# A change to a kernel

A Trainium2 kernel in raw Bass. Each change is traced through the code before it is run; then its result is given, and at the end why.

## The inputs

The reference program's inputs, by name, type and shape:

~~~text
x: float32 [4, 256, 256]
ctx_512: float32 [4, 256, 64]
g_xattn: float32 [1]
g_ffn: float32 [1]
L0_xattn_W0: float32 [8, 64, 32]
L0_xattn_a_self0: float32 [8, 32]
L0_xattn_a_neigh0: float32 [8, 32]
L0_xattn_b0: float32 [8, 32]
L0_xattn_W1: float32 [8, 256, 32]
L0_xattn_a_self1: float32 [8, 32]
L0_xattn_a_neigh1: float32 [8, 32]
L0_xattn_b1: float32 [8, 32]
L0_ffn_Wg1: float32 [8, 256]
L0_ffn_Wg2: float32 [8, 8]
L0_ffn_Wup: float32 [8, 128, 256]
L0_ffn_bup: float32 [8, 128]
L0_ffn_Wdown: float32 [8, 256, 128]
L0_ffn_bdown: float32 [8, 256]
~~~

## The kernel

This version passes the check below. Parts that the changes do not touch are left out, as marked.

~~~python
from contextlib import ExitStack
import numpy as np
import concourse.bass as bass
from concourse import mybir
ALU = mybir.AluOpType
ACT = mybir.ActivationFunctionType
AX = mybir.AxisListType
F32 = mybir.dt.float32
F32R = mybir.dt.float32r
BF16 = mybir.dt.bfloat16
I32 = mybir.dt.int32
U32 = mybir.dt.uint32
P = 128
B, N, D = 4, 256, 256
FIN = 64
H, FO = 8, 32
E, HE = 8, 128
T = B * N
NT = T // P
C = N // P
STEPS = B * E
WARM_MMS = 12
FILL_MMS = 2
PICK_LAG = 8
DOWN_LAG = PICK_LAG + 3
# ... lines 26 to 44 stand in the diff
EPS = 1e-5
MASK = 1e10
LRELU = 0.2
PK_B0, PK_GATE, PK_BUP, PK_WG1, PK_WG2 = 0, 2, 4, 12, 28
PK = PK_WG2 + E * E
def build(nc, x, ctx_t, w0, small, w1, bias_2, b0_r, b1_r, wup, wdown, bdown_2, check_w, avec, out):
    with ExitStack() as stack:
        def sb(name, shape, dt=F32):
            return stack.enter_context(nc.sbuf_tensor(name, shape, dt))
        def sem(name):
            return stack.enter_context(nc.semaphore(name))
# ... lines 56 to 81 left out
        expert_no = sb("expert_no", [P, E])
# ... lines 83 to 95 left out
        xa = sb("xa", [P, NT, D])
# ... lines 97 to 114 left out
        rstd = sb("rstd", [P, NT])
        shift = sb("shift", [P, NT])
        xn = sb("xn", [P, NT, D])
        xt_hi, xt_lo = sb("xt_hi", [P, B, C, N], F32R), sb("xt_lo", [P, B, C, N], F32R)
        gate_in = sb("gate_in", [P, NT, E])
        gate_h = sb("gate_h", [P, NT, E])
        gate_prod = sb("gate_prod", [P, C, E, E])
        logits = sb("logits", [P, NT, E])
        ltop = sb("ltop", [P, NT, 8])
        lidx = sb("lidx", [P, NT, 8], U32)
# ... lines 125 to 132 stand in the diff
        score_parts = sb("score_parts", [P, NT, 4, 32])
        score_t = sb("score_t", [P, B, N], F32R)
        score_rows = sb("score_rows", [P, B - FIRST_SPREAD, N])
        score_bc = sb("score_bc", [P, B - FIRST_SPREAD, E, N])
        score_hbm = {b: nc.dram_tensor(f"score_hbm{b}", [1, E * N], F32) for b in range(FIRST_SPREAD, B)}
        act_sb = sb("act_sb", [P, SILU_SLOTS, N])
        hid = sb("hid", [P, 2, N])
        hid_hi, hid_lo = sb("hid_hi", [P, HID_SLOTS, N], F32R), sb("hid_lo", [P, HID_SLOTS, N], F32R)
        out_sb = sb("out_sb", [P, NT, D])
        pick_f = out_sb[:, 0:E * P // D, :].rearrange("k a (b n) -> k (a b) n", n=P)
# ... lines 143 to 148 left out
        mask, a01_bc, a23_bc, b_bc = slots(xn[:])
# ... lines 150 to 166 left out
        x_in = [sem(f"x_in{b}") for b in range(B)]
        ctx_ld, ctx2_ld, w0_ld, small_ld, w1_ld, bias_ld, wup_ld, wdown_ld, bdown_ld, check_ld = (
            sem(n) for n in ("ctx_ld", "ctx2_ld", "w0_ld", "small_ld", "w1_ld", "bias_ld", "wup_ld", "wdown_ld", "bdown_ld", "check_ld"))
        warm_rdy, warm_mm = sem("warm_rdy"), sem("warm_mm")
        raw_zero, ident_bf_rdy, ident_rdy, pick_raw, pick_rdy, consts_rdy, ones_r_rdy, gates_rdy, bias_zero, bdown_zero, score_zero, ctx_ones = (
            sem(n) for n in ("raw_zero", "ident_bf_rdy", "ident_rdy", "pick_raw", "pick_rdy", "consts_rdy", "ones_r_rdy",
                             "gates_rdy", "bias_zero", "bdown_zero", "score_zero", "ctx_ones"))
        wup_hi_rdy, wup_lo_rdy, wup_lo3_rdy = sem("wup_hi_rdy"), sem("wup_lo_rdy"), sem("wup_lo3_rdy")
        wdown_hi_rdy, wdown_lo_rdy, bdown_hi_rdy, bdown_rdy, wg1_hi_rdy, wg1_lo_rdy, bias_hi_rdy, bias_rdy = (
            sem(n) for n in ("wdown_hi_rdy", "wdown_lo_rdy", "bdown_hi_rdy", "bdown_rdy", "wg1_hi_rdy", "wg1_lo_rdy",
                             "bias_hi_rdy", "bias_rdy"))
        top_rdy, onehot_rdy, onehot2_rdy, turn_mm, onehot_t_rdy, twice_mm, source0_rdy, source_rdy, leader_rdy = (
            sem(n) for n in ("top_rdy", "onehot_rdy", "onehot2_rdy", "turn_mm", "onehot_t_rdy", "twice_mm",
                             "source0_rdy", "source_rdy", "leader_rdy"))
        leader_st, leader2_ld, z_st, rows_ld = ({b: sem(f"{n}{b}") for b in range(FIRST_PICKED, B)}
                                                for n in ("leader_st", "leader2_ld", "z_st", "rows_ld"))
        feat0_mm, neg0_rdy, exp0_rdy, h1_rdy = (sem(n) for n in ("feat0_mm", "neg0_rdy", "exp0_rdy", "h1_rdy"))
        feat1_mm, neg1_rdy, exp1_rdy, z_rdy, gather_mm, xa_rdy = (
            sem(n) for n in ("feat1_mm", "neg1_rdy", "exp1_rdy", "z_rdy", "gather_mm", "xa_rdy"))
        peaks_part, peaks_rdy, peaks_mm, peak_max_rdy, peak_diag_rdy, peaks_all_mm, peaks_all_rdy = (
            sem(n) for n in ("peaks_part", "peaks_rdy", "peaks_mm", "peak_max_rdy", "peak_diag_rdy", "peaks_all_mm",
                             "peaks_all_rdy"))
        check_step, xsq_rdy, flag_step, good_rdy, good_mm, flag_rdy = (
            sem(n) for n in ("check_step", "xsq_rdy", "flag_step", "good_rdy", "good_mm", "flag_rdy"))
        stat_rdy, mv_rdy, veps_rdy, rstd_rdy, shift_rdy, xn_rdy, xn2_rdy, xt_mm, xt_hi_rdy, xt_lo_rdy = (
            sem(n) for n in ("stat_rdy", "mv_rdy", "veps_rdy", "rstd_rdy", "shift_rdy", "xn_rdy", "xn2_rdy", "xt_mm",
                             "xt_hi_rdy", "xt_lo_rdy"))
# ... lines 194 to 200 stand in the diff
                             "stored"))
        g_bc_ld, g_graph_ld, g_stat, g_mv, g_vec, g_sqrt, g_feat_mm, g_feat, g_diag, g_row_mm, g_max, g_exp = (
            sem(n) for n in ("g_bc_ld", "g_graph_ld", "g_stat", "g_mv", "g_vec", "g_sqrt", "g_feat_mm", "g_feat", "g_diag",
                             "g_row_mm", "g_max", "g_exp"))
        g_alpha, g_alpha_mm, g_alpha_t, g_out_mm, g_z, g_neg, g_zexp, g_h, g_h_mm, g_h_t, g_xa = (
            sem(n) for n in ("g_alpha", "g_alpha_mm", "g_alpha_t", "g_out_mm", "g_z", "g_neg", "g_zexp", "g_h", "g_h_mm",
                             "g_h_t", "g_xa"))
        block = stack.enter_context(nc.Block())
        VEC_HEAD = 5
# ... lines 210 to 216 stand in the diff
            return slice(C * b, C * b + C)
        def act_out(n):
            return act_sb[:, n % SILU_SLOTS, :]
        def score_marks(run, b):
            return 2 * (run * B + b + 1) + run * (B - FIRST_SPREAD) + max(0, b + 1 - FIRST_SPREAD)
        def down_sums(b, t):
            return bank[:, XT, 0:D] if (b, t) == (B - 1, 1) else bank[:, DOWN[b % 2], t * D:(t + 1) * D]
        def turned_bank():
            return bank[:, TURN, 0:N].bitcast(BF16).rearrange("p (c n) -> p c n", c=C)
        def up_bank(n):
# ... lines 227 to 240 left out
        def _(sp):
# ... lines 242 to 269 left out
            def score_out(run, b):
                k = b - FIRST_SPREAD
                sp.wait_ge(score_rows_rdy, run * (B - FIRST_SPREAD) + k + 1)
# ... lines 273 to 275 left out
                sp.dma_start(score_bc[:, k, :, :].rearrange("p e n -> p (e n)"),
                             score_hbm[b][:].broadcast_to([P, E * N])).then_inc(score_bc_ld[b], 16)
# ... lines 278 to 288 left out
            def general():
                sp.dma_start(b_bc[:, 0, :], b0_r.broadcast_to([P, H * FO])).then_inc(g_bc_ld, 16)
                sp.dma_start(b_bc[:, 1, :], b1_r.broadcast_to([P, H * FO])).then_inc(g_bc_ld, 16)
                for k in range(4):
                    sp.dma_start(a_bc[k][:, 0, :], avec[k].rearrange("h o -> (h o)").rearrange("(a n) -> a n", a=1)
                                 .broadcast_to([P, H * FO])).then_inc(g_bc_ld, 16)
# ... lines 295 to 301 left out
        def row_power(pool, run, b):
            nb = run * B + b
            pool.wait_ge(veps_rdy, 2 * nb + 2)
            nc.gpsimd.tensor_tensor(rstd[:, pair(b)], veps[:, pair(b)], powers[:, 0:C], ALU.pow).then_inc(rstd_rdy, 1)
            pool.wait_ge(rstd_rdy, nb + 1)
            nc.gpsimd.tensor_tensor(shift[:, pair(b)], nmean[:, pair(b)], rstd[:, pair(b)], ALU.mult).then_inc(shift_rdy, 1)
        def scores(pool, run, b):
            nb = run * B + b
            r = pair(b)
            done = [(run * (B - 1) + b - 1) * SCORE_STEPS]
            last = done[0] + SCORE_STEPS
            def link(ins, chained=True):
                done[0] += 1
# ... lines 315 to 330 stand in the diff
            if nb == 1:
                pool.wait_ge(score_zero, 1)
            if b >= FIRST_SPREAD:
                nc.gpsimd.tensor_copy(score_parts[:, r, ROW_PART, 0:E], score[:, r, :]).then_inc(score_rdy, 1)
            hi, whole = (v.rearrange("p t (a e) -> p t a e", a=1).broadcast_to([P, C, 2, E])
                         for v in (score_hi[:, r, :].bitcast(F32), score[:, r, :]))
            nc.gpsimd.tensor_copy(score_parts[:, r, 0:2, 0:E], hi).then_inc(score_rdy, 1)
            nc.gpsimd.tensor_tensor(score_parts[:, r, 0:2, E:2 * E], whole, hi,
                                    ALU.subtract).then_inc(score_rdy, 1)
            assert done[0] == last
        @block.gpsimd
        def _(pool):
# ... lines 343 to 356 left out
            nc.gpsimd.iota(expert_no[:], pattern=[[1, E]], base=0, channel_multiplier=0,
# ... lines 358 to 362 left out
            def rows_onehot(b):
                for t in range(C * b, C * b + C):
                    pool.wait_ge(top_rdy, t + 1)
                    nc.gpsimd.tensor_scalar(onehot[:, t, :], x_sb[:, t, :], top[:, t, 0:1], None,
                                            ALU.is_equal).then_inc(onehot2_rdy, 1)
# ... lines 368 to 394 left out
            row_power(pool, 0, 0)
# ... lines 396 to 400 left out
            row_power(pool, 0, 1)
            fetch(2)
            fetch(3)
            row_power(pool, 0, 2)
            scores(pool, 0, 1)
            done = [0]
            def link(ins):
                done[0] += 1
                ins.then_inc(check_step, 1)
                pool.wait_ge(check_step, done[0])
            def tt(o, a, b, op):
                link(nc.gpsimd.tensor_tensor(o, a, b, op))
            def ts(o, a, *rest):
                link(nc.gpsimd.tensor_scalar(o, a, *rest))
            def check_bound():
# ... lines 416 to 418 left out
                tt(feat0, cmax, c0, ALU.mult)
                tt(a0, as0, an0, ALU.add)
                tt(a1, as1, an1, ALU.add)
                tt(l1, feat0, b0max, ALU.add)
                ts(l1, l1, 1.0, None, ALU.max)
                tt(l1, l1, c1, ALU.mult)
                tt(l1, l1, a1, ALU.mult)
                tt(l0, feat0, a0, ALU.mult)
                tt(total, l0, l1, ALU.add)
                ts(margin, total, 3.0 / MASK, 200.0 / MASK + 2e-6, ALU.mult, ALU.add)
            def check_rows():
                pool.wait_ge(xsq_rdy, NT)
                ts(rms[:], xsq[:], 1.0 / D, EPS, ALU.mult, ALU.add)
                tt(rms[:], rms[:], powers[:, NT:2 * NT], ALU.pow)
                tt(lead[:], top[:, :, 0], top[:, :, 1], ALU.subtract)
                ts(size[:], top[:, :, 0], -1.0, 0.0, ALU.mult, ALU.max)
                ts(good[:], top[:, :, 0], 0.0, None, ALU.max)
                tt(size[:], size[:], good[:], ALU.add)
                tt(size[:], size[:], rms[:], ALU.add)
                ts(size[:], size[:], 2e-6, None, ALU.mult)
            def check_lead():
                ts(need[:], rms[:], bound[:, 6:7], None, ALU.mult)
# ... lines 441 to 448 stand in the diff
            check_lead()
            def general():
                for b in range(B):
                    row_power(pool, 1, b)
                for b in range(1, B):
                    scores(pool, 1, b)
            on_general(pool, general)
# ... lines 456 to 466 stand in the diff
        def act_diff(act, run, b):
            act.wait_ge(ldiff_rdy, run * B + b + 1)
            nc.scalar.activation(lth[:, pair(b)], ldiff[:, pair(b)], ACT.Tanh, scale=0.5).then_inc(lth_rdy, 1)
        def act_scores(act, run, b):
            act.wait_ge(score_mm, run * B + b + 1)
            if b >= FIRST_SPREAD:
                nc.scalar.copy(score_rows[ROW_AT:ROW_AT + E, b - FIRST_SPREAD, :],
                               bank[ROW_AT:ROW_AT + E, ROUTE, 0:N]).then_inc(score_rows_rdy, 1)
            nc.scalar.copy(score_t[:, b, :], bank[:, ROUTE, 0:N]).then_inc(score_t_rdy, 1)
        def act_silu(act, run, k):
            n = run * STEPS + k
# ... lines 478 to 480 left out
            nc.scalar.activation(act_out(n), bank[:, up_bank(n), 0:N], ACT.Silu,
                                 bias=bup_sb[:, k % E:k % E + 1]).then_inc(silu_rdy, 1)
        def act_hid(act, run, k):
            n = run * STEPS + k
            act.wait_ge(hid_rdy, n + 1)
            if n >= HID_SLOTS:
                act.wait_ge(down_mm, n - HID_SLOTS + 1)
            nc.scalar.copy(hid_hi[:, n % HID_SLOTS, :], hid[:, n % 2, :]).then_inc(hid_hi_rdy, 1)
        def act_experts(act, run, extra):
# ... lines 490 to 503 stand in the diff
                    act_scores(act, run, SCORE_AT[i])
                for step in extra.get(i, ()):
                    step()
                if run == 0 and i in SQUARE_STEPS:
                    t = SQUARE_STEPS.index(i)
                    nc.scalar.activation(out_sq(t), x_sb[:, t, :], ACT.Square, accum_out=xsq[:, t:t + 1]).then_inc(xsq_rdy, 1)
        def out_sq(t):
            return h1[:, t // 2, t % 2, :]
        @block.scalar
        def _(act):
# ... lines 514 to 525 left out
            def minus0(b):
                act.wait_ge(feat0_mm, b + 1)
                nc.scalar.activation(elu_exp[:, b, :, :], both(FEAT0[b]), ACT.Relu, scale=-1.0).then_inc(neg0_rdy, 1)
            def exp0(b):
                act.wait_ge(neg0_rdy, b + 1)
                nc.scalar.activation(elu_exp[:, b, :, :], elu_exp[:, b, :, :], ACT.Exp, scale=-1.0).then_inc(exp0_rdy, 1)
            def minus1(b):
                act.wait_ge(feat1_mm, b + 1)
                nc.scalar.activation(elu_exp[:, b, :, :], both(FEAT1[b]), ACT.Relu, scale=-1.0).then_inc(neg1_rdy, 1)
            def exp1(b):
                act.wait_ge(neg1_rdy, b + 1)
                nc.scalar.activation(elu_exp[:, b, :, :], elu_exp[:, b, :, :], ACT.Exp, scale=-1.0).then_inc(exp1_rdy, 1)
# ... lines 538 to 557 left out
            wup_part(1)
            wup_part(2)
            wup_part(3)
            source_copy(1)
            minus1(1)
            exp1(1)
            minus1(2)
            act_xt(act, 0, 0)
            exp1(2)
            minus1(3)
# ... lines 568 to 574 stand in the diff
                    nc.scalar.activation(grstd[:], gve[:], ACT.Sqrt).then_inc(g_sqrt, 1)
                    for l in range(2):
                        act.wait_ge(g_feat_mm, b * 2 + (l + 1))
                        nc.scalar.copy(feat, bank[:, 0, :]).then_inc(g_feat, 1)
                        with act.Fori(0, H) as h:
                            turn = b * (2 * H) + h + (l * H + 1)
                            act.wait_ge(g_max, turn)
                            for c in range(C):
                                nc.scalar.activation(pr[:, c, :], sc2[:, c, :], ACT.Exp, bias=nmax[:, c:c + 1],
                                                     accum_out=psum_p[:, c:c + 1]).then_inc(g_exp, 1)
                            act.wait_ge(g_alpha_mm, turn)
                            nc.scalar.copy(alpha_t, bank[:, 2, :]).then_inc(g_alpha_t, 1)
                        act.wait_ge(g_z, b * 2 + (l + 1))
                        nc.scalar.activation(gneg, gz, ACT.Relu, scale=-1.0).then_inc(g_neg, 1)
                        act.wait_ge(g_neg, b * 2 + (l + 1))
                        nc.scalar.activation(gexp, gneg, ACT.Exp, scale=-1.0).then_inc(g_zexp, 1)
                        if l == 0:
                            act.wait_ge(g_h_mm, b + 1)
# ... lines 593 to 599 stand in the diff
            nb = run * B + b
            if nb == 0:
                pe.wait_ge(ident_rdy, 1)
                pe.wait_ge(source_rdy, 1)
            else:
                pe.wait_ge(xt_lo_rdy, nb)
                pe.wait_ge(gate_in_rdy, nb)
            if b == 0:
                pe.wait_ge(xn_rdy, C * (run + 1))
            else:
                pe.wait_ge(xn2_rdy, run * (NT - C) + C * b)
            for c in range(C):
                for t in range(C):
                    mm = nc.tensor.transpose(both(XT)[:, c, t * P:(t + 1) * P], xn[:, C * b + t, c * P:(c + 1) * P], ident[:])
            mm.then_inc(xt_mm, 1)
        def pe_gate(pe, run, b):
            nb = run * B + b
            if nb == 0:
                pe.wait_ge(wg1_lo_rdy, 1)
            pe.wait_ge(xt_lo_rdy, nb + 1)
# ... lines 620 to 626 left out
        def pe_score(pe, run, b):
            nb = run * B + b
            pe.wait_ge(score_rdy, score_marks(run, b))
            if nb >= 1:
                pe.wait_ge(score_t_rdy, nb)
# ... lines 632 to 647 left out
        def pe_up(pe, run, k):
            n = run * STEPS + k
# ... lines 650 to 674 left out
        def pe_pick(pe, run, k):
            n = run * STEPS + k
# ... lines 677 to 686 left out
        def pe_down(pe, run, k):
            n = run * STEPS + k
            b, e = k // E, k % E
            nb = run * B + b
# ... lines 691 to 694 left out
            if e == 0 and nb < 2:
                pe.wait_ge(z_rdy, B - nb)
            if e == 0 and nb >= 2:
                pe.wait_ge(out_rdy, (nb - 1) * C)
# ... lines 699 to 702 left out
            for t in range(C):
# ... lines 704 to 712 left out
                if k == STEPS - 1 and t == 0:
                    mm.then_inc(first_half_mm, 1)
            mm.then_inc(down_mm, 1)
        def pe_experts(pe, run, extra):
            for i in range(SLOTS):
                if i < STEPS:
                    pe_up(pe, run, i)
                if PICK_LAG <= i < PICKED + PICK_LAG:
                    pe_pick(pe, run, i - PICK_LAG)
                for step in extra.get(i, ()):
                    step()
                if i in GATE_AT:
                    pe_gate(pe, run, GATE_AT[i])
                if i >= DOWN_LAG:
                    pe_down(pe, run, i - DOWN_LAG)
                if i in XT_AT:
# ... lines 729 to 737 stand in the diff
        @block.tensor
        def _(pe):
            def turn(b):
                if b == 0:
                    pe.wait_ge(ident_bf_rdy, 1)
                else:
                    pe.wait_ge(onehot_t_rdy, b)
                if b == 0:
                    pe.wait_ge(onehot_rdy, C)
                else:
# ... lines 748 to 877 left out
        def dve_stats(dve, run, b):
            for t in range(C * b, C * b + C):
                if run == 0:
                    dve.wait_ge(xa_rdy, t + 1)
                nc.vector.bn_stats(stat[:, t, :], xa[:, t, :]).then_inc(stat_rdy, 1)
        def dve_aggr(dve, run, b):
            for t in range(C * b, C * b + C):
                dve.wait_ge(stat_rdy, NT * run + t + 1)
                nc.vector.bn_aggr(mv[:, t, :], stat[:, t, :]).then_inc(mv_rdy, 1)
            dve.wait_ge(mv_rdy, C * (run * B + b + 1))
            nc.vector.tensor_scalar(veps[:, pair(b)], mv[:, pair(b), 1], EPS, None, ALU.add).then_inc(veps_rdy, 1)
            nc.vector.tensor_scalar(nmean[:, pair(b)], mv[:, pair(b), 0], -1.0, None, ALU.mult).then_inc(veps_rdy, 1)
        def dve_norm(dve, run):
            dve.wait_ge(rstd_rdy, run * B + 1)
            for t in range(C):
                nc.vector.tensor_scalar(xn[:, t, :], xa[:, t, :], mv[:, t, 0:1], rstd[:, t:t + 1],
                                        ALU.subtract, ALU.mult).then_inc(xn_rdy, 1)
# ... lines 895 to 897 left out
        def dve_gate_sum(dve, run, b):
            dve.wait_ge(gate_mm, run * B + b + 1)
            nc.vector.tensor_reduce(gate_in[:, pair(b), :],
                                    bank[:, XT, 0:C * 2 * E].rearrange("p (t k e) -> p t e k", t=C, k=2),
                                    AX.X, ALU.add).then_inc(gate_in_rdy, 1)
        def dve_logits(dve, run, b):
            nb = run * B + b
            r = pair(b)
            done = [nb * LOGIT_STEPS]
            def link(ins, chained=True):
                done[0] += 1
                ins.then_inc(logit_step, 1)
                if chained:
                    dve.wait_ge(logit_step, done[0])
            dve.wait_ge(gate_h_rdy, nb + 1)
            link(nc.vector.tensor_tensor(gate_prod[:],
                                         gate_h[:, r, :].rearrange("p t (a k) -> p t a k", a=1).broadcast_to([P, C, E, E]),
                                         wg2_sb.rearrange("p (a e) k -> p a e k", a=1).broadcast_to([P, C, E, E]), ALU.mult))
            link(nc.vector.tensor_reduce(logits[:, r, :], gate_prod[:], AX.X, ALU.add))
            for t in range(C * b, C * b + C):
                link(nc.vector.max(ltop[:, t, :], logits[:, t, :]), t == C * b + C - 1)
# ... lines 919 to 924 stand in the diff
            done = [run * FIRST_STEPS]
            def link(ins, chained=True):
                done[0] += 1
                ins.then_inc(first_step, 1)
                if chained:
                    dve.wait_ge(first_step, done[0])
            dve.wait_ge(lidx_rdy, C * (run * B + 1))
            link(nc.vector.tensor_copy(lidx_f[:, r, 0:2], lidx[:, r, 0:2]))
            link(nc.vector.tensor_tensor(same[:],
                                         expert_no[:].rearrange("p (t a e) -> p t a e", t=1, a=1).broadcast_to([P, C, 2, E]),
                                         lidx_f[:, r, 0:2].rearrange("p t (k a) -> p t k a", a=1).broadcast_to([P, C, 2, E]),
                                         ALU.is_equal), False)
            dve.wait_ge(lth_rdy, run * B + 1)
            link(nc.vector.tensor_scalar(prob0[:, :, 0], lth[:, r], 0.5, 0.5, ALU.mult, ALU.add), False)
            link(nc.vector.tensor_scalar(prob0[:, :, 1], lth[:, r], -0.5, 0.5, ALU.mult, ALU.add))
            link(nc.vector.tensor_tensor(hit0[:], same[:],
                                         prob0[:].rearrange("p t (k a) -> p t k a", a=1).broadcast_to([P, C, 2, E]), ALU.mult))
            link(nc.vector.tensor_tensor(score[:, r, :], hit0[:, :, 0, :], hit0[:, :, 1, :], ALU.add))
            link(nc.vector.tensor_copy(score_hi[:, r, :], score[:, r, :]))
# ... lines 944 to 947 left out
            hi, whole = (v.rearrange("p t (a e) -> p t a e", a=1).broadcast_to([P, C, 2, E])
                         for v in (score_hi[:, r, :].bitcast(F32), score[:, r, :]))
# ... lines 950 to 953 left out
        def dve_weigh(dve, run, k):
            n = run * STEPS + k
# ... lines 956 to 965 left out
            nc.vector.tensor_tensor(hid[:, n % 2, :], act_out(n), weight, ALU.mult).then_inc(hid_rdy, 1)
        def dve_weigh_lo(dve, run, k):
            n = run * STEPS + k
# ... lines 969 to 973 left out
        def dve_finish(dve, run, b):
# ... lines 975 to 980 left out
            for t in range(C):
                if (b, t) == (B - 1, 1):
                    dve.wait_ge(down_mm, (run + 1) * STEPS)
                nc.vector.scalar_tensor_tensor(out=out_sb[:, C * b + t, :], in0=down_sums(b, t),
                                               scalar=gates[:, 1:2], in1=xa[:, C * b + t, :],
                                               op0=ALU.mult, op1=ALU.add).then_inc(out_rdy, 1)
        def dve_experts(dve, run, extra):
            for i in range(STEPS + PICK_LAG + 1):
                if PICK_LAG <= i < STEPS + PICK_LAG:
# ... lines 990 to 995 stand in the diff
                    step()
                if i in FINISH_AT:
# ... lines 998 to 1005 stand in the diff
            nc.vector.memset(warm_in[:].bitcast(F32), 1.0).then_inc(warm_rdy, 1)
            nc.vector.memset(ctx_sb[FIN:P, :], 1.0).then_inc(ctx_ones, 1)
            nc.vector.memset(bias_sb[:], 0.0).then_inc(bias_zero, 1)
            nc.vector.memset(ones_r[:].bitcast(F32), 1.0).then_inc(ones_r_rdy, 1)
            nc.vector.memset(bdown_sb[:], 0.0).then_inc(bdown_zero, 1)
            nc.vector.memset(score_parts[:], 0.0).then_inc(score_zero, 1)
            nc.vector.memset(peaks[:], 0.0).then_inc(peaks_part, 1)
            def rows_top(b):
                dve.wait_ge(x_in[b], 16)
                for t in range(C * b, C * b + C):
                    nc.vector.max(top[:, t, :], x_sb[:, t, :]).then_inc(top_rdy, 1)
            def rows_onehot(b):
                for t in range(C * b, C * b + C):
                    dve.wait_ge(top_rdy, t + 1)
                    nc.vector.tensor_scalar(onehot[:, t, :], x_sb[:, t, :], top[:, t, 0:1], None,
                                            ALU.is_equal).then_inc(onehot_rdy, 1)
# ... lines 1022 to 1025 left out
            def elu0(b):
                dve.wait_ge(exp0_rdy, b + 1)
                nc.vector.scalar_tensor_tensor(out=h1[:, b, :, :], in0=elu_exp[:, b, :, :], scalar=-1.0,
                                               in1=both(FEAT0[b]), op0=ALU.add, op1=ALU.max).then_inc(h1_rdy, 1)
            def elu1(b):
                dve.wait_ge(exp1_rdy, b + 1)
                nc.vector.scalar_tensor_tensor(out=elu_exp[:, b, :, :], in0=elu_exp[:, b, :, :], scalar=-1.0,
                                               in1=both(FEAT1[b]), op0=ALU.add, op1=ALU.max).then_inc(z_rdy, 1)
# ... lines 1034 to 1038 left out
            def wdown_part(q):
                _, es = quarter(q)
                if q == 0:
                    dve.wait_ge(wdown_ld, 16)
                    dve.wait_ge(wdown_hi_rdy, 16)
                nc.vector.tensor_tensor(wdown_lo[:, es, :], wdown_sb[:, es, :], wdown_hi[:, es, :].bitcast(F32),
                                        ALU.subtract).then_inc(wdown_lo_rdy, 1)
            def gated(b):
                if b == 0:
                    dve.wait_ge(gates_rdy, 1)
                if b > 0:
                    if b < FIRST_PICKED:
                        dve.wait_ge(gather_mm, C + b)
                    else:
                        dve.wait_ge(rows_ld[b], 16 * C)
                    nc.vector.scalar_tensor_tensor(out=xa[:, pair(b), :], in0=both(GATHER[b][0]) if b < FIRST_PICKED else rows[:, b, :, :],
                                                   scalar=gates[:, 0:1], in1=x_sb[:, pair(b), :], op0=ALU.mult, op1=ALU.add).then_inc(xa_rdy, C)
                    return
                for t in range(C):
                    dve.wait_ge(gather_mm, t + 1)
                    nc.vector.scalar_tensor_tensor(out=xa[:, C * b + t, :], in0=bank[:, GATHER[b][t], t * D:(t + 1) * D],
                                                   scalar=gates[:, 0:1], in1=x_sb[:, C * b + t, :],
                                                   op0=ALU.mult, op1=ALU.add).then_inc(xa_rdy, 1)
# ... lines 1062 to 1082 left out
            gated(0)
            dve_stats(dve, 0, 0)
            dve_aggr(dve, 0, 0)
# ... lines 1086 to 1091 left out
            gated(1)
            dve_stats(dve, 0, 1)
            dve_gate_sum(dve, 0, 0)
            dve_aggr(dve, 0, 1)
# ... lines 1096 to 1098 left out
            def check_ctx():
                dve.wait_ge(peaks_part, 1)
                nc.vector.tensor_reduce(peaks[0:FIN, 0:1], ctx_sb[0:FIN, :], AX.X, ALU.max, apply_absolute_value=True).then_inc(peaks_part, 1)
            def check_weights():
# ... lines 1103 to 1105 left out
                nc.vector.tensor_reduce(colsum[:, 0:2], w0t, AX.X, ALU.add, apply_absolute_value=True).then_inc(peaks_part, 1)
                nc.vector.tensor_reduce(colsum[:, 2:4], w1t, AX.X, ALU.add, apply_absolute_value=True).then_inc(peaks_part, 1)
            def check_small():
                nc.vector.tensor_reduce(peaks[0:H, 3:7], a_sb[:], AX.X, ALU.add, apply_absolute_value=True).then_inc(peaks_part, 1)
# ... lines 1110 to 1113 left out
            def check_peak_max():
                dve.wait_ge(peaks_mm, 1)
                nc.vector.tensor_reduce(peak_max[:], bank[:, CHECK, CHECK_COL:CHECK_COL + P], AX.X, ALU.max
                                        ).then_inc(peak_max_rdy, 1)
                dve.wait_ge(peak_max_rdy, 1)
                nc.vector.tensor_scalar(peak_diag[:], ident[:], peak_max[:, 0:1], None, ALU.mult).then_inc(peak_diag_rdy, 1)
            def check_peaks_all():
                dve.wait_ge(peaks_all_mm, 1)
                nc.vector.tensor_copy(peaks_all[:], bank[:, CHECK, CHECK_COL:CHECK_COL + 8]).then_inc(peaks_all_rdy, 1)
            def check_flag():
                dve.wait_ge(good_mm, 1)
                nc.vector.tensor_reduce(flag_f[:], bank[:, CHECK, CHECK_COL:CHECK_COL + NT], AX.X, ALU.min).then_inc(flag_step, 1)
                dve.wait_ge(flag_step, 1)
# ... lines 1127 to 1137 stand in the diff
                    nc.vector.bn_stats(xstat[:, t, :], x_sb[:, t, :]).then_inc(g_stat, 1)
                for t in range(NT):
                    dve.wait_ge(g_stat, t + 1)
                    nc.vector.bn_aggr(xmv[:, t, :], xstat[:, t, :]).then_inc(g_mv, 1)
                dve.wait_ge(g_mv, NT)
                with dve.Fori(0, B) as b:
                    def link(ins, base):
                        ins.then_inc(g_vec, 1)
                        dve.wait_ge(g_vec, base)
                    g0 = b * VEC_GRAPH
                    link(nc.vector.tensor_scalar(gve[:], xmv[:, bass.ds(b * C, C), 1], EPS, None, ALU.add), g0 + 1)
                    dve.wait_ge(g_sqrt, b + 1)
                    link(nc.vector.reciprocal(grstd[:], grstd[:]), g0 + 2)
                    for c in range(C):
                        rows = x_sb[:, bass.ds(b * C + c, 1), :].rearrange("p a n -> p (a n)")
                        link(nc.vector.tensor_scalar(mask[:, c, :], rows, xmv[:, bass.ds(b * C + c, 1), 0],
                                                     grstd[:, c:c + 1], ALU.subtract, ALU.mult), g0 + (3 + c))
                    link(nc.vector.tensor_scalar(mask, mask, -1.0, 1.0, ALU.mult, ALU.add), g0 + 5)
                    link(nc.vector.tensor_scalar(mask, mask, -MASK, None, ALU.mult), g0 + 6)
                    dve.wait_ge(g_bc_ld, 96)
                    for l in range(2):
                        l0 = g0 + (6 + l * VEC_LAYER)
                        dve.wait_ge(g_feat, b * 2 + (l + 1))
                        for k in range(2):
                            link(nc.vector.tensor_tensor(fprod, feat,
                                                         a_bc[2 * l + k].broadcast_to([P, C, H * FO]),
                                                         ALU.mult), l0 + (2 * k + 1))
                            nc.vector.tensor_reduce(att[:, k, :, :], fprod.rearrange("p c (h o) -> p c h o", h=H),
                                                    AX.X, ALU.add).then_inc(g_vec, 1)
                            if k == 0:
                                dve.wait_ge(g_vec, l0 + 2)
                        with dve.Fori(0, H) as h:
# ... lines 1170 to 1172 left out
                            for j in range(C):
                                ins = nc.vector.tensor_scalar(diag[:, j, :], ident[:], att[:, 1, j, bass.ds(h, 1)], None, ALU.mult)
                            ins.then_inc(g_diag, 1)
                            dve.wait_ge(g_row_mm, turn)
                            for i in range(C):
                                link(nc.vector.tensor_scalar(sc[:, i, :], bank[:, 1, 0:N], att[:, 0, i, bass.ds(h, 1)],
                                                             None, ALU.add), h0 + (1 + i))
                            link(nc.vector.scalar_tensor_tensor(out=sc2, in0=sc, scalar=LRELU, in1=sc,
                                                                op0=ALU.mult, op1=ALU.max), h0 + 3)
                            link(nc.vector.tensor_tensor(sc2, sc2, mask, ALU.add), h0 + 4)
                            nc.vector.tensor_reduce(nmax[:], sc2, AX.X, ALU.max, negate=True).then_inc(g_max, 1)
                            dve.wait_ge(g_exp, turn * 2)
                            link(nc.vector.reciprocal(rsum[:], psum_p[:]), h0 + 5)
                            for i in range(C):
                                nc.vector.tensor_scalar(alpha[:, i, :], pr[:, i, :], rsum[:, i:i + 1], None,
                                                        ALU.mult).then_inc(g_alpha, 1)
                        dve.wait_ge(g_out_mm, b * (2 * H) + (l + 1) * H)
                        nc.vector.tensor_tensor(gz, bank[:, 3, :].rearrange("p (c n) -> p c n", c=C),
                                                b_bc[:, l:l + 1, :].broadcast_to([P, C, H * FO]), ALU.add).then_inc(g_z, 1)
                        dve.wait_ge(g_zexp, b * 2 + (l + 1))
                        nc.vector.scalar_tensor_tensor(out=gh, in0=gexp, scalar=-1.0, in1=gz, op0=ALU.add,
                                                       op1=ALU.max).then_inc(g_h, 1)
                        dve.wait_ge(g_h, b * 2 + (l + 1))
                    nc.vector.scalar_tensor_tensor(out=xa[:, bass.ds(b * C, C), :], in0=gh, scalar=gates[:, 0:1], in1=x_sb[:, bass.ds(b * C, C), :],
                                                   op0=ALU.mult, op1=ALU.add).then_inc(g_xa, 1)
                    dve.wait_ge(g_xa, b + 2)
                for b in range(B):
                    dve_stats(dve, 1, b)
                    dve_aggr(dve, 1, b)
                dve_norm(dve, 1)
                dve_xt(dve, 1, 0)
                dve_gate_sum(dve, 1, 0)
                dve_logits(dve, 1, 0)
                dve_route(dve, 1)
                dve_experts(dve, 1, {})
            on_general(dve, general)
_OUT = ("out", (B, N, D))
def kernel(x, ctx_512, g_xattn, g_ffn, L0_xattn_W0, L0_xattn_a_self0, L0_xattn_a_neigh0, L0_xattn_b0, L0_xattn_W1,
# ... lines 1211 to 1223 left out
    small = np.concatenate([
        b0.reshape(C, P).T,
        np.broadcast_to(np.concatenate([a(g_xattn), a(g_ffn)]).reshape(1, 2), (P, 2)),
        a(L0_ffn_bup).T,
        by_partition(a(L0_ffn_Wg1).T),
        np.broadcast_to(a(L0_ffn_Wg2).reshape(1, E * E), (P, E * E)),
# ... lines 1230 to 1257 left out
~~~

## The check

Each version is built for the chip and then run in the instruction-level simulator with its race detector on. The run must end, and the outputs must be finite and agree with the reference within bounds. A version can fail by a data race, a semaphore race, a deadlock, NaN or inf, wrong values, a read of memory that it has not written, or a refusal by the build. The simulator fills memory that was never written with NaN and refuses most reads of bytes that still belong to an earlier tile.

## Change 1, to the kernel above

~~~diff
--- before.py
+++ after.py
@@ -26,19 +26,21 @@
 SILU_SLOTS = PICK_LAG + 2
 HID_SLOTS = 4
 SLOTS = STEPS + DOWN_LAG
-NORM_AT = {3: 1, 12: 2, 18: 3}
-XT_AT = {6: 1, 13: 2, 19: 3}
-XT_LOW_AT = {6: 1, 13: 2, 20: 3}
-GATE_AT = {8: 1, 14: 2, 21: 3}
-LOGITS_AT = {9: 1, 15: 2, 22: 3}
-DIFF_AT = {10: 1, 16: 2, 23: 3}
-SCORE_AT = {7: 0, 14: 1, 18: 2, 25: 3}
-FINISH_AT = {21: 0, 28: 1, 36: 2}
+NORM_AT = {2: ((1, 0),), 3: ((1, 1),), 11: ((2, 0), (2, 1)), 16: ((3, 0),), 17: ((3, 1),)}
+XT_AT = {5: 1, 13: 2, 19: 3}
+XT_LOW_AT = {5: 1, 13: 2, 19: 3}
+GATE_AT = {8: 1, 15: 2, 21: 3}
+TANH_AT = {9: 1, 16: 2, 22: 3}
+LOGITS_AT = {10: 1, 16: 2, 22: 3}
+DIFF_AT = {1: 0, 11: 1, 17: 2, 23: 3}
+SCORE_AT = {6: 0, 14: 1, 20: 2, 26: 3}
+FINISH_AT = {23: 0, 28: 1, 36: 2}
+CHECK_AT = 25
 FIRST_SPREAD = 2
 PICKED = FIRST_SPREAD * E
 ROW_AT = 64
 FIRST_PICKED = 2
-SQUARE_STEPS = (11, 16, 17, 20, 21, 22, 23, 24)
+SQUARE_STEPS = (12, 15, 18, 20, 21, 22, 23, 24)
 WQ = 4
 EQ = E // WQ
 KS = 32 + 2 * E
@@ -125,8 +127,7 @@
         lidx_f = sb("lidx_f", [P, NT, 8])
         ldiff = sb("ldiff", [P, NT])
         lth = sb("lth", [P, NT])
-        prob = sb("prob", [P, 2, NT])
-        hit = sb("hit", [P, 2, NT, E])
+        pool_same, pool_hit, pool_prob = sb("pool_same", [P, NT, 2, E]), sb("pool_hit", [P, C, 2, E]), sb("pool_prob", [P, C, 2])
         same, hit0, prob0 = sb("same", [P, C, 2, E]), sb("hit0", [P, C, 2, E]), sb("prob0", [P, C, 2])
         score = sb("score", [P, NT, E])
         score_hi = sb("score_hi", [P, NT, E], F32R)
@@ -194,7 +195,7 @@
         gate_mm, gate_in_rdy, gate_h_rdy, logit_step, ldiff_rdy, lidx_rdy, lth_rdy, score_step, first_step, score_rdy, score_mm, score_t_rdy = (
             sem(n) for n in ("gate_mm", "gate_in_rdy", "gate_h_rdy", "logit_step", "ldiff_rdy", "lidx_rdy", "lth_rdy",
                              "score_step", "first_step", "score_rdy", "score_mm", "score_t_rdy"))
-        score_rows_rdy = sem("score_rows_rdy")
+        score_rows_rdy, lidx_f_rdy, same_rdy = sem("score_rows_rdy"), sem("lidx_f_rdy"), sem("same_rdy")
         score_st, score_bc_ld = ({b: sem(f"{n}{b}") for b in range(FIRST_SPREAD, B)} for n in ("score_st", "score_bc_ld"))
         up_mm, pick_mm, silu_rdy, hid_rdy, hid_hi_rdy, hid_lo_rdy, down_mm, first_half_mm, out_rdy, stored = (
             sem(n) for n in ("up_mm", "pick_mm", "silu_rdy", "hid_rdy", "hid_hi_rdy", "hid_lo_rdy", "down_mm", "first_half_mm", "out_rdy",
@@ -210,7 +211,7 @@
         VEC_LAYER = 4 + H * VEC_HEAD
         VEC_GRAPH = 6 + 2 * VEC_LAYER
         LOGIT_STEPS = 2 + C
-        SCORE_STEPS = 9
+        SCORE_STEPS = 5
         ROW_PART = ROW_AT // 32
         FIRST_STEPS = 7
         def pair(b):
@@ -315,16 +316,13 @@
                 ins.then_inc(score_step, 1)
                 if chained:
                     pool.wait_ge(score_step, done[0])
-            pool.wait_ge(lidx_rdy, C * (nb + 1))
-            link(nc.gpsimd.tensor_copy(lidx_f[:, r, 0:2], lidx[:, r, 0:2]))
             pool.wait_ge(lth_rdy, nb + 1)
-            link(nc.gpsimd.tensor_scalar(prob[:, 0, r], lth[:, r], 0.5, 0.5, ALU.mult, ALU.add), False)
-            link(nc.gpsimd.tensor_scalar(prob[:, 1, r], lth[:, r], -0.5, 0.5, ALU.mult, ALU.add))
-            for k in range(2):
-                for t in range(C * b, C * b + C):
-                    link(nc.gpsimd.tensor_scalar(hit[:, k, t, :], expert_no[:], lidx_f[:, t, k:k + 1], prob[:, k, t:t + 1],
-                                                 ALU.is_equal, ALU.mult), k == 1 and t == C * b + C - 1)
-            link(nc.gpsimd.tensor_tensor(score[:, r, :], hit[:, 0, r, :], hit[:, 1, r, :], ALU.add))
+            link(nc.gpsimd.tensor_scalar(pool_prob[:, :, 0], lth[:, r], 0.5, 0.5, ALU.mult, ALU.add), False)
+            link(nc.gpsimd.tensor_scalar(pool_prob[:, :, 1], lth[:, r], -0.5, 0.5, ALU.mult, ALU.add))
+            pool.wait_ge(same_rdy, run * (B - 1) + b)
+            link(nc.gpsimd.tensor_tensor(pool_hit[:], pool_same[:, r, :, :],
+                                         pool_prob[:].rearrange("p t (k a) -> p t k a", a=1).broadcast_to([P, C, 2, E]), ALU.mult))
+            link(nc.gpsimd.tensor_tensor(score[:, r, :], pool_hit[:, :, 0, :], pool_hit[:, :, 1, :], ALU.add))
             link(nc.gpsimd.tensor_copy(score_hi[:, r, :], score[:, r, :]))
             if run >= 1:
                 pool.wait_ge(score_mm, run * B)
@@ -441,8 +439,8 @@
                 tt(need[:], need[:], size[:], ALU.add)
                 tt(lead[:], lead[:], need[:], ALU.subtract)
                 nc.gpsimd.tensor_scalar(good[:], lead[:], 0.0, None, ALU.is_gt).then_inc(good_rdy, 1)
+            row_power(pool, 0, 3)
             scores(pool, 0, 2)
-            row_power(pool, 0, 3)
             scores(pool, 0, 3)
             check_rows()
             check_bound()
@@ -456,11 +454,10 @@
         def act_xt(act, run, b):
             act.wait_ge(xt_mm, run * B + b + 1)
             nc.scalar.copy(xt_hi[:, b, :, :], both(XT)).then_inc(xt_hi_rdy, 1)
-        def act_norm(act, run, b):
+        def act_norm(act, run, b, t):
             act.wait_ge(shift_rdy, run * B + b + 1)
-            for t in range(C):
-                nc.scalar.activation(xn[:, C * b + t, :], xa[:, C * b + t, :], ACT.Identity, bias=shift[:, C * b + t:C * b + t + 1],
-                                     scale=rstd[:, C * b + t:C * b + t + 1]).then_inc(xn2_rdy, 1)
+            nc.scalar.activation(xn[:, C * b + t, :], xa[:, C * b + t, :], ACT.Identity, bias=shift[:, C * b + t:C * b + t + 1],
+                                 scale=rstd[:, C * b + t:C * b + t + 1]).then_inc(xn2_rdy, 1)
         def act_gate(act, run, b):
             act.wait_ge(gate_in_rdy, run * B + b + 1)
             nc.scalar.activation(gate_h[:, pair(b), :], gate_in[:, pair(b), :], ACT.Tanh).then_inc(gate_h_rdy, 1)
@@ -490,14 +487,14 @@
             for i in range(STEPS + PICK_LAG):
                 if i < STEPS:
                     act_silu(act, run, i)
-                if i in LOGITS_AT:
-                    act_gate(act, run, LOGITS_AT[i])
+                if i in TANH_AT:
+                    act_gate(act, run, TANH_AT[i])
                 if i in DIFF_AT:
                     act_diff(act, run, DIFF_AT[i])
                 if i >= PICK_LAG:
                     act_hid(act, run, i - PICK_LAG)
-                if i in NORM_AT:
-                    act_norm(act, run, NORM_AT[i])
+                for b, t in NORM_AT.get(i, ()):
+                    act_norm(act, run, b, t)
                 if i in XT_AT:
                     act_xt(act, run, XT_AT[i])
                 if i in SCORE_AT:
@@ -568,7 +565,7 @@
             exp1(3)
             nc.scalar.preload_act_table(ACT.Silu)
             act_gate(act, 0, 0)
-            act_experts(act, 0, {2: [lambda: act_diff(act, 0, 0)]})
+            act_experts(act, 0, {})
             def general():
                 with act.Fori(0, B) as b:
                     act.wait_ge(g_vec, b * VEC_GRAPH + 1)
@@ -593,7 +590,6 @@
                             nc.scalar.copy(gh_t, bank[:, 4, :]).then_inc(g_h_t, 1)
                 act_xt(act, 1, 0)
                 act_gate(act, 1, 0)
-                act_diff(act, 1, 0)
                 act_experts(act, 1, {})
             on_general(act, general)
         def pe_xt(pe, run, b):
@@ -729,9 +725,9 @@
                     pe_xt(pe, run, XT_AT[i])
                 if i in SCORE_AT:
                     pe_score(pe, run, SCORE_AT[i])
-                if run == 0 and i == 3 * E + 1:
+                if run == 0 and i == CHECK_AT + 1:
                     pe_peaks_turn(pe)
-                if run == 0 and i == 3 * E + 3:
+                if run == 0 and i == CHECK_AT + 3:
                     pe_peaks_spread(pe)
                 if run == 0 and i == STEPS + 5:
                     pe_good_count(pe)
@@ -919,6 +915,14 @@
             nc.vector.tensor_tensor(ldiff[:, r], ltop[:, r, 0], ltop[:, r, 1], ALU.subtract).then_inc(ldiff_rdy, 1)
             for t in range(C * b, C * b + C):
                 nc.vector.max_index(lidx[:, t, :], ltop[:, t, :], logits[:, t, :]).then_inc(lidx_rdy, 1)
+            if b >= 1:
+                dve.wait_ge(lidx_rdy, C * (nb + 1))
+                nc.vector.tensor_copy(lidx_f[:, r, 0:2], lidx[:, r, 0:2]).then_inc(lidx_f_rdy, 1)
+                dve.wait_ge(lidx_f_rdy, run * (B - 1) + b)
+                nc.vector.tensor_tensor(pool_same[:, r, :, :],
+                                        expert_no[:].rearrange("p (t a e) -> p t a e", t=1, a=1).broadcast_to([P, C, 2, E]),
+                                        lidx_f[:, r, 0:2].rearrange("p t (k a) -> p t k a", a=1).broadcast_to([P, C, 2, E]),
+                                        ALU.is_equal).then_inc(same_rdy, 1)
             assert done[0] == (nb + 1) * LOGIT_STEPS
         def dve_route(dve, run):
             r = pair(0)
@@ -990,6 +994,8 @@
                     dve_weigh(dve, run, i - PICK_LAG)
                 if i > PICK_LAG:
                     dve_weigh_lo(dve, run, i - PICK_LAG - 1)
+                if i in GATE_AT:
+                    dve_gate_sum(dve, run, GATE_AT[i])
                 if i in LOGITS_AT:
                     dve_logits(dve, run, LOGITS_AT[i])
                 for step in extra.get(i, ()):
@@ -998,8 +1004,6 @@
                     dve_finish(dve, run, FINISH_AT[i])
                 if i in XT_LOW_AT:
                     dve_xt(dve, run, XT_LOW_AT[i])
-                if i in GATE_AT:
-                    dve_gate_sum(dve, run, GATE_AT[i])
             dve_finish(dve, run, B - 1)
         @block.vector
         def _(dve):
@@ -1127,11 +1131,11 @@
                 nc.vector.tensor_scalar(flag_f[:], flag_f[:], float(P), None, ALU.is_lt).then_inc(flag_step, 1)
                 dve.wait_ge(flag_step, 2)
                 nc.vector.tensor_copy(flag[:], flag_f[:]).then_inc(flag_rdy, 1)
-            dve_experts(dve, 0, {0: [lambda: wdown_part(0)], 7: [lambda: wdown_part(1)], 8: [lambda: wdown_part(2)],
-                                 9: [lambda: gated(2)], 10: [lambda: dve_stats(dve, 0, 2), lambda: dve_aggr(dve, 0, 2)],
-                                 11: [lambda: wdown_part(3)], 12: [lambda: gated(3)], 14: [lambda: dve_stats(dve, 0, 3)],
-                                 16: [lambda: dve_aggr(dve, 0, 3)], 17: [check_ctx], 19: [check_weights], 23: [check_small],
-                                 3 * E + 2: [check_peak_max], 3 * E + 4: [check_peaks_all], STEPS + 6: [check_flag]})
+            dve_experts(dve, 0, {0: [lambda: wdown_part(0)], 6: [lambda: wdown_part(1)], 7: [lambda: gated(2)],
+                                 8: [lambda: dve_stats(dve, 0, 2)], 9: [lambda: dve_aggr(dve, 0, 2)], 11: [lambda: wdown_part(2)],
+                                 12: [lambda: gated(3)], 14: [lambda: wdown_part(3), lambda: dve_stats(dve, 0, 3)],
+                                 15: [lambda: dve_aggr(dve, 0, 3)], 18: [check_ctx], 20: [check_weights], CHECK_AT: [check_small],
+                                 CHECK_AT + 2: [check_peak_max], CHECK_AT + 4: [check_peaks_all], STEPS + 7: [check_flag]})
             def general():
                 nc.vector.memset(nmax[:], 0.0).then_inc(g_xa, 1)
                 for t in range(NT):
~~~

### Trace

1. The diff, in order:
   - Step tables: NORM_AT holds (b, t) pairs; TANH_AT and CHECK_AT are new; XT, GATE, LOGITS, DIFF, SCORE, FINISH and SQUARE steps move.
   - Tiles `prob`, `hit` go; `pool_same`, `pool_hit`, `pool_prob` come.
   - Semaphores `lidx_f_rdy`, `same_rdy` are added.
   - SCORE_STEPS goes 9 to 5.
   - Pool `scores` is shortened; `row_power(pool, 0, 3)` precedes `scores(pool, 0, 2)`.
   - `act_norm` does one tile per call.
   - `act_gate` follows TANH_AT; `act_diff` for b=0 moves into DIFF_AT at 1, in both runs.
   - The PE peak steps follow CHECK_AT.
   - `dve_logits` builds `lidx_f` and `pool_same` for b >= 1.
   - `dve_gate_sum` precedes `dve_logits` in a step; the extras are re-timed.

2. Space and counts. Removed: 64 + 512 bytes per partition; added: 512 + 128 + 16, so growth is 80 bytes. Two more semaphores join the list. The pool links are two prob, hit, score, score_hi: 5, with base `(run * (B - 1) + b - 1) * SCORE_STEPS`. `assert done[0] == last` holds.

3. Is each operand of the shortened `scores` legal and written first? `pool_prob[:, :, 0]` and `[:, :, 1]` are written; the second link waits on count 2, covering the unchained first. `pool_hit` multiplies `pool_same[:, r, :, :]` by a [P, C, 2, E] broadcast, all SBUF, so the rule against Pool touching PSUM is respected. Each result has a chained wait before its reader, and the single-buffer `pool_prob` of b=2 is written only after b=1's multiply was waited on. Clean.

4. Who writes `pool_same` and `lidx_f`? DVE, in `dve_logits`. `max_index` increments `lidx_rdy`; `dve.wait_ge(lidx_rdy, C * (nb + 1))` gives 4 at nb=1, 8 at nb=3, 12 at run 1 b=1: two per graph, b=0 included. The `is_equal` after the copy then waits `lidx_f_rdy` at `run * (B - 1) + b`: 1, 2, 3, then 4, 5, 6. The Trainium skill's VectorE page warns that a DRAIN does not make a same-engine read-after-write safe; these two waits supply what is needed. Pool waits `same_rdy` at the same numbers before its read.

5. Is `expert_no` ready for DVE? Pool writes it by iota. `dve_route` already reads it on DVE; its placement and the constants' wait are left out. The new reader runs at step 10, whose `dve_gate_sum(1)` at step 8 follows `dve_xt(1)`, `xn2_rdy`, `shift_rdy`, and so Pool work issued after the iota. The completion wait itself is not printed.

6. Can run 1 overwrite `pool_same` while Pool of run 0 reads it? `check_flag` waits `good_mm`, which follows `good_rdy`, issued by Pool after all three `scores`, each with waited links. Closed.

7. Early ACT steps. `act_diff(0)` now follows silu(1), formerly silu(2) in run 0. In run 1 it formerly preceded the experts, so `dve_route(1)` now waits through up(0) and up(1). Those need graph 0's `dve_xt(1, 0)`, issued before `dve_route(1)`; the first picks come at step 8. No cycle. Norm (1,0) at step 2 needs `shift_rdy` 2, from `dve_aggr(0, 1)` before the experts. PE step 5 `pe_xt(1)` waits `xn2_rdy` 2, reached at ACT 3; ACT 5 and DVE 5 follow it.

8. Graph 1. PE 8: pick(0) (scored at 6), then gate(1), needing `xt_lo_rdy` 2 from DVE 5. DVE 8 gate_sum sets `gate_in_rdy` 2; ACT 9 tanh; DVE 10 logits; ACT 11 diff waits `ldiff_rdy` 2; Pool `scores(1)`; PE 14 and ACT 14 score; pick(8) at PE 16. silu(11) reuses slot 1, freed by weigh(1) at DVE 9. Every wait points to an earlier item.

9. Graph 2. gated at DVE 7 (rows fetched after `row_power(1)`; `fetch` is unprinted), stats 8, aggr 9, `row_power(2)` before `scores(1)`. ACT 11 writes both norms, `xn2_rdy` 4. PE 13 `pe_xt(2)` waits `gate_in_rdy` 2; DVE 13 xt; PE 15 gate; DVE 15 sum; ACT 16 tanh before hid(8); DVE 16 logits; ACT 17 diff.

10. Does ACT 16 norm (3,0) deadlock with Pool? It needs `shift_rdy` 4. `scores(2)` needs `lth_rdy` 3 from ACT 17, after that norm. With the pool order swapped, `row_power(3)` needs only `veps_rdy` 8 from DVE 15 and `scores(1)` done. DVE 15 in turn needs gate(2) at PE 15 and pick(7). The swap is what closes it.

11. Graph 3. PE 19 xt waits `xn2_rdy` 6 (ACT 17) and `gate_in_rdy` 3. ACT 19 and DVE 19 follow, then PE 21 gate, DVE 21 sum, ACT 22 tanh, DVE 22 logits, ACT 23 diff. PE 20 score(2) waits marks 2*3 + 1 = 7; Pool supplies 3 after the earlier 4. PE 26 score(3) waits 10. weigh(16) at DVE 24 and weigh(24) at DVE 32 come after these.

12. Bank XT. `pe_gate` waits `xt_lo_rdy`; the next `pe_xt` waits `gate_in_rdy`. Both readers, ACT's copy and DVE, precede these. finish(0) at DVE 23 reads DOWN[0]; down(16) at PE 27 waits `out_rdy` 2. finish(1) at 28 precedes down(24) at PE 35. No collision follows.

13. `wdown_lo` quarters, two experts each: parts at DVE 0, 6, 11, 14; users down(0), (2), (4), (6) at PE 11, 13, 15, 17. In order. `pe_down`'s waits for them are left out.

14. Bound check. DVE 25, PE 26, DVE 27, PE 28, DVE 29 alternate. PE 27 down(16) needs `hid_lo_rdy` of DVE 25. good_count stays at PE 37 and `check_flag` moves to DVE 39, inside the 41 trips. CHECK's bank number is unprinted; peaks_turn still directly follows score(3). SQUARE_STEPS keeps eight entries, so `xsq_rdy` reaches 8.

15. Forecast: no fault appears in the printed lines. The riskiest new access is Pool's read of `pool_same`, closed by `pool.wait_ge(same_rdy, run * (B - 1) + b)`; the riskiest wait is ACT 16's norm, closed by the `row_power` swap. The version should pass; the leftover risk is in unprinted SP, fetch and bank lines.

Verdict before the run: it passes the check (chance of passing: 86 in 100).

### Result

The version passed the check. It also gave the right result on a Trainium2 chip.

## Why change 1 passed

A near version deadlocked:

~~~text
DeadlockException: Deadlock detected!
simulate(): machine quiescent with 22 timeline(s) still parked — deadlock:
  core 0 I-1392: parked on SemWait { wait: SyncWait { sync_type: semaphore, id: 210, ant_name: Some("silu_rdy"), wait_mode: sem_ge_imm, wait_value: Some(18), wait_reg: None }, receive_overhead_ns: 29 }
  core 0 I-245: parked on SemWait { wait: SyncWait { sync_type: semaphore, id: 195, ant_name: Some("lth_rdy"), wait_mode: sem_ge_imm, wait_value: Some(3), wait_reg: None }, receive_overhead_ns: 35 }
[cut]
~~~

From that version to this one:

~~~diff
--- before.py
+++ after.py
@@ -440,6 +440,6 @@
                 tt(lead[:], lead[:], need[:], ALU.subtract)
                 nc.gpsimd.tensor_scalar(good[:], lead[:], 0.0, None, ALU.is_gt).then_inc(good_rdy, 1)
+            row_power(pool, 0, 3)
             scores(pool, 0, 2)
-            row_power(pool, 0, 3)
             scores(pool, 0, 3)
             check_rows()
~~~

ACT runs its queue in order. At step 16 the new `NORM_AT` puts `act_norm(3, 0)` there, and that call waits `shift_rdy` at 4. Only `row_power(pool, 0, 3)` brings `shift_rdy` to 4 in run 0. At step 17 the new `DIFF_AT` puts `act_diff` for graph 2, which raises `lth_rdy` to 3, the value `scores(pool, 0, 2)` waits for first.

The near version issued `scores(pool, 0, 2)` before `row_power(pool, 0, 3)`. Pool then held at `lth_rdy` 3, while ACT held at `shift_rdy` 4 before it could reach the Tanh: a cycle on every schedule. The message's wait on `lth_rdy` with value 3 is that first wait. The wait on `silu_rdy` 18 fits ACT having stopped after the 17th Silu, at step 16; its waiter is in left-out lines.

Here `row_power(pool, 0, 3)` comes first. It needs `veps_rdy` 8, from DVE step 15, which does not depend on that Tanh. The old kernel had the later Pool order, but was safe because `DIFF_AT` 16 came before `NORM_AT` 18 on ACT.

The deciding rule is in the code: each in-order queue must be able to reach the increment that the other awaits.

The trace in hindsight. The forecast was right. Step 10 decided it: it put ACT 16's wait on `shift_rdy` 4 against Pool's wait on `lth_rdy` 3 from ACT 17, and named the order of the Pool calls as what closes the cycle. The near run confirms it. Step 5 rested on left-out lines for the wait that makes `expert_no` ready on DVE, step 9 on `fetch`, step 13 on the unprinted waits of `pe_down`, and step 14 on CHECK's bank. The pass under the race detector settles these for the simulator; the chip run showed a right result.

To carry over. When a step table moves one engine's wait earlier than an increment it issues, check that the engine which answers that wait does not itself wait first for that increment.
